# A change to a kernel

A Trainium2 kernel in raw Bass. Each change is traced through the code before it is run; then its result is given, and at the end why.

## The inputs

From the reference program:

~~~python
kernel_name = 'mk_seq_preln_d1_jaxref_r4_0c29ff'
_drawn_inputs = setup_inputs
def setup_inputs(seed: int=0):
    np.random.seed(seed)
    _w = jnp.asarray
    def _L0_attn_setup():
        import jax, jax.numpy as jnp
        import numpy as np
        B, S, D = (2, 512, 512)
        H, HD = (16, 128)
        RD = 64
        ND = HD - RD
        KVR, QR = (128, 256)
        BASE = 10000.0
        NEG = -1e+30
        def _apply_rope(t):
            half = RD // 2
            seq = t.shape[2]
            inv_freq = 1.0 / BASE ** (jnp.arange(half, dtype=jnp.float32) / half)
            ang = jnp.arange(seq, dtype=jnp.float32)[:, None] * inv_freq
            cos, sin = (jnp.cos(ang), jnp.sin(ang))
            t1, t2 = (t[..., :half], t[..., half:])
            return jnp.concatenate([t1 * cos - t2 * sin, t1 * sin + t2 * cos], axis=-1)
        key = jax.random.key(seed)
        ks = jax.random.split(key, 9)
        def w(k, shape):
            return jax.random.normal(k, shape, jnp.float32) * shape[0] ** (-0.5)
        return {'x': jax.random.normal(ks[0], (B, S, D), jnp.float32), 'Wq_down': w(ks[1], (D, QR)), 'Wq_up': w(ks[2], (QR, H * ND)), 'Wq_rope': w(ks[3], (QR, H * RD)), 'Wkv_down': w(ks[4], (D, KVR)), 'Wk_up': w(ks[5], (KVR, H * ND)), 'Wk_rope': w(ks[6], (D, H * RD)), 'Wv_up': w(ks[7], (KVR, H * HD)), 'Wo': w(ks[8], (H * HD, D))}
    _L0_attn_in = _L0_attn_setup()
    def _L0_ffn_setup():
        import jax, jax.numpy as jnp
        import numpy as np
        D_MODEL = 512
        D_EXPERT = 2048
        EPS = 1e-08
        def ternary_quant(w):
            scale = jnp.mean(jnp.abs(w)) + EPS
            q = jnp.clip(jnp.round(w / scale), -1.0, 1.0) * scale
            return w + jax.lax.stop_gradient(q - w)
        key = jax.random.key(seed)
        k_x, k_up, k_gate, k_down = jax.random.split(key, 4)
        std_in = 1.0 / np.sqrt(D_MODEL)
        std_exp = 1.0 / np.sqrt(D_EXPERT)
        return {'x': jax.random.normal(k_x, (4, 512, D_MODEL), dtype=jnp.float32), 'W_up': jax.random.normal(k_up, (D_EXPERT, D_MODEL), dtype=jnp.float32) * std_in, 'W_gate': jax.random.normal(k_gate, (D_EXPERT, D_MODEL), dtype=jnp.float32) * std_in, 'W_down': jax.random.normal(k_down, (D_MODEL, D_EXPERT), dtype=jnp.float32) * std_exp}
    _L0_ffn_in = _L0_ffn_setup()
    _d = {'L0_attn_x': _L0_attn_in['x'], 'L0_attn_Wq_down': _L0_attn_in['Wq_down'], 'L0_attn_Wq_up': _L0_attn_in['Wq_up'], 'L0_attn_Wq_rope': _L0_attn_in['Wq_rope'], 'L0_attn_Wkv_down': _L0_attn_in['Wkv_down'], 'L0_attn_Wk_up': _L0_attn_in['Wk_up'], 'L0_attn_Wk_rope': _L0_attn_in['Wk_rope'], 'L0_attn_Wv_up': _L0_attn_in['Wv_up'], 'L0_attn_Wo': _L0_attn_in['Wo'], 'L0_ffn_W_up': _L0_ffn_in['W_up'], 'L0_ffn_W_gate': _L0_ffn_in['W_gate'], 'L0_ffn_W_down': _L0_ffn_in['W_down']}
    _x0 = _d['L0_attn_x']
    _d['L0_attn_x'] = jax.random.normal(jax.random.fold_in(jax.random.key(seed), 1), (1, 2048, 512), dtype=_x0.dtype)
    del _x0
    return _d
def setup_inputs(seed=0):
    import zlib
    import numpy as np
    out = dict(_drawn_inputs(seed))
    spreads = {}
    factors = {}
    for name, (base, spread) in spreads.items():
        noise = np.random.default_rng([zlib.crc32(name.encode()), seed]).standard_normal(out[name].shape)
        drawn = base * np.exp(spread * noise) if base else spread * noise
        out[name] = jnp.asarray(drawn.astype(out[name].dtype))
    for name, factor in factors.items():
        out[name] = (out[name] * factor).astype(out[name].dtype)
    return out
~~~

## The kernel

This version passes the check below. Parts that the changes do not touch are left out, as marked.

~~~python
from contextlib import ExitStack
import numpy as np
import concourse.bass as bass
from concourse import mybir
ALU = mybir.AluOpType
ACT = mybir.ActivationFunctionType
AX_X = mybir.AxisListType.X
F32 = mybir.dt.float32
F32R = mybir.dt.float32r
BF16 = mybir.dt.bfloat16
P = 128
LN_EPS = 1e-5
QUANT_EPS = 1e-8
NEG = -1e30
ROPE_BASE = 10000.0
T, D = 2048, 512
H, HD, RD = 16, 128, 64
HALF = RD // 2
ND = HD - RD
QR, KVR = 256, 128
E = 2048
KD = D // P
KQ = QR // P
NT = T // P
CH = 512
NC = T // CH
PAIRS = H // 2
SCALE = float(HD) ** -0.5
def parts(hi, lo):
    return ((hi, hi), (hi, lo), (lo, hi))
def latents(nc, hbm, keep, xT, qlatT, kvT):
    ident, kv = keep["ident"], keep["kv"]
    NL = KQ + 1
    LAT0 = 2
    with ExitStack() as ctx:
        def sb(name, shape, dt=F32):
            return ctx.enter_context(nc.sbuf_tensor(name, shape, dt))
        def sem(name):
            return ctx.enter_context(nc.semaphore(name))
# ... lines 40 to 47 left out
        ps = ctx.enter_context(nc.psum_tensor("ps_lat", [P, 8, CH], F32))
# ... lines 49 to 59 left out
        wlat_hi_ready = sem("wlat_hi_ready")
        wlat_lo_ready = sem("wlat_lo_ready")
        lat_ready = sem("lat_ready")
        lat_hi_ready = sem("lat_hi_ready")
        lat_lo_ready = sem("lat_lo_ready")
        kv_hi_turned = sem("kv_hi_turned")
        kv_lo_turned = sem("kv_lo_turned")
# ... lines 67 to 72 stand in the diff
            sp.dma_start(ident[:], hbm["ident"]).then_inc(ident_loaded, 16)
            for q in range(4):
                sp.dma_start(x[:, 4 * q:4 * q + 4, :],
                             hbm["x"].rearrange("(t p) d -> p t d", p=P)[:, 4 * q:4 * q + 4, :]
                             ).then_inc(x_loaded[q], 16)
            sp.dma_start(w_raw[:, :, 0:QR],
                         hbm["Wq_down"].rearrange("(k p) n -> p k n", p=P)).then_inc(wlat_loaded, 16)
# ... lines 80 to 82 left out
        def _(dve):
# ... lines 84 to 90 left out
            nc.vector.tensor_scalar(std[:, :], mv[:, :, 1], LN_EPS, None, ALU.add).then_inc(var_ready, 1)
# ... lines 92 to 94 left out
            with dve.Fori(0, NT // 2) as i:
                for j in range(2):
                    t = 2 * i + j
                    nc.vector.tensor_scalar(xn[:, j, :], x[:, bass.ds(t, 1), :],
                                            mv[:, bass.ds(t, 1), 0], rstd[:, bass.ds(t, 1)],
                                            ALU.subtract, ALU.mult).then_inc(xn_ready, 1)
                for j in range(2):
                    cols = bass.ds((2 * i + j) * P, P)
                    dve.wait_ge(xt_hi_ready, j + 1)
                    nc.vector.tensor_tensor(xT[1][:, :, cols],
                                            ps[:, j, :].rearrange("p (k n) -> p k n", k=KD),
                                            xT[0][:, :, cols].bitcast(F32),
                                            ALU.subtract).then_inc(xt_lo_ready, 1)
                dve.sem_inc(xt_hi_ready, -2)
            dve.wait_ge(wlat_hi_ready, 1)
            nc.vector.tensor_tensor(w[1][:], w_raw[:], w[0][:].bitcast(F32),
                                    ALU.subtract).then_inc(wlat_lo_ready, 1)
# ... lines 112 to 119 stand in the diff
                nc.vector.tensor_copy(kv[1][:, 4 * b:4 * b + 4, :],
                                      ps[:, 4 + b, :].rearrange("p (t n) -> p t n", t=4))
        @block.scalar
        def _(act):
            act.wait_ge(var_ready, 1)
            nc.scalar.activation(std[:, :], std[:, :], ACT.Sqrt).then_inc(std_ready, 1)
            act.wait_ge(wlat_loaded, 32)
            nc.scalar.copy(w[0][:], w_raw[:]).then_inc(wlat_hi_ready, 1)
            with act.Fori(0, NT // 2) as i:
                for j in range(2):
                    act.wait_ge(xt_ready, j + 1)
                    nc.scalar.copy(xT[0][:, :, bass.ds((2 * i + j) * P, P)],
                                   ps[:, j, :].rearrange("p (k n) -> p k n", k=KD)).then_inc(xt_hi_ready, 1)
                act.sem_inc(xt_ready, -2)
# ... lines 134 to 140 stand in the diff
                nc.scalar.copy(kv[0][:, 4 * b:4 * b + 4, :],
                               ps[:, b, :].rearrange("p (t n) -> p t n", t=4))
        @block.tensor
        def _(pe):
            pe.wait_ge(ident_loaded, 16)
            pe.sem_inc(xt_lo_ready, 2)
            with pe.Fori(0, NT // 2) as i:
                for j in range(2):
                    pe.wait_ge(xn_ready, j + 1)
                    pe.wait_ge(xt_lo_ready, j + 1)
                    for k in range(KD):
                        last = nc.tensor.transpose(ps[:, j, k * P:(k + 1) * P],
                                                   xn[:, j, k * P:(k + 1) * P], ident[:, :])
                    last.then_inc(xt_ready, 1)
# ... lines 155 to 158 left out
            pe.sem_inc(lat_lo_ready, NL)
            with pe.Fori(0, NC) as c:
                for m in range(NL):
                    pe.wait_ge(lat_lo_ready, m + 1)
                    n = 0
                    for k in range(KD):
                        for a, b in parts(0, 1):
                            last = nc.tensor.matmul(ps[:, LAT0 + m, :], w[a][:, k, m * P:(m + 1) * P],
                                                    xT[b][:, k, bass.ds(c * CH, CH)],
                                                    start=(n == 0), stop=(n == 3 * KD - 1))
                            n += 1
                    last.then_inc(lat_ready, 1)
                pe.sem_inc(lat_lo_ready, -NL)
            pe.wait_ge(lat_lo_ready, NL)
            for b in range(NT // 4):
                for part, done in ((0, kv_hi_turned), (1, kv_lo_turned)):
                    for q in range(4):
                        t = 4 * b + q
                        last = nc.tensor.transpose(ps[:, 4 * part + b, q * P:(q + 1) * P],
                                                   kvT[part][:, t * P:(t + 1) * P].bitcast(F32), ident[:, :])
                    last.then_inc(done, 1)
def heads_inputs(nc, hbm, keep, xT, qlatT, kvT):
    ident = keep["ident"]
    ROT_Q, ROT_K, PLAIN_Q, PLAIN_K = 0, KQ, KQ + KD, 2 * KQ + KD
    NSL = 2 * KQ + KD + 1
    Q, K = 0, 1
    ROT = ((K, ROT_K, xT, KD), (Q, ROT_Q, qlatT, KQ))
    PLAIN = ((Q, PLAIN_Q, qlatT, KQ), (K, PLAIN_K, [z[:].rearrange("p (k n) -> p k n", k=1) for z in kvT], 1))
    PLAIN0, WV_BANK, WVO0 = 2, 4, 5
    with ExitStack() as ctx:
        def sb(name, shape, dt=F32):
            return ctx.enter_context(nc.sbuf_tensor(name, shape, dt))
        def sem(name):
            return ctx.enter_context(nc.semaphore(name))
# ... lines 193 to 200 left out
        by_cos = sb("by_cos", [P, 2, CH])
        by_sin = sb("by_sin", [P, 2, CH])
        rot_out = sb("rot_out", [P, 2, CH])
        plain_out = sb("plain_out", [P, 2, CH])
        ps = ctx.enter_context(nc.psum_tensor("ps_proj", [P, 8, CH], F32))
# ... lines 206 to 226 left out
        def load_weights(sp, pair):
            cols, heads = bass.ds(pair * P, P), bass.ds(pair * 2, 2)
            for name, s0, k in (("Wq_rope", ROT_Q, KQ), ("Wk_rope", ROT_K, KD),
                                ("Wq_up", PLAIN_Q, KQ), ("Wk_up", PLAIN_K, 1)):
# ... lines 231 to 236 left out
        def rotary_views(j, part, f):
            raw = w_raw[:, 0:PLAIN_Q, :].rearrange("p k (h f r) -> p k f h r", h=2, f=2)[:, :, f]
            put = w[j][part][:, 0:PLAIN_Q, :].rearrange("p k (f h r) -> p k f h r", h=2, f=2)[:, :, f]
            return put, raw
        def split_hi(j):
            for f in range(2):
                put, raw = rotary_views(j, 0, f)
                nc.scalar.copy(put, raw)
            nc.scalar.copy(wo[0][:], wo_raw[:])
            nc.scalar.copy(w[j][0][:, PLAIN_Q:NSL, :], w_raw[:, PLAIN_Q:NSL, :]).then_inc(w_hi_ready, 1)
        def split_lo(j):
            for f in range(2):
                put, raw = rotary_views(j, 1, f)
                nc.gpsimd.tensor_tensor(put, raw, rotary_views(j, 0, f)[0].bitcast(F32), ALU.subtract)
            nc.gpsimd.tensor_tensor(wo[1][:], wo_raw[:], wo[0][:].bitcast(F32), ALU.subtract)
            nc.gpsimd.tensor_tensor(w[j][1][:, PLAIN_Q:NSL, :], w_raw[:, PLAIN_Q:NSL, :],
                                    w[j][0][:, PLAIN_Q:NSL, :].bitcast(F32),
                                    ALU.subtract).then_inc(w_lo_ready, 1)
        block = ctx.enter_context(nc.Block())
        @block.sync
        def _(sp):
# ... lines 258 to 260 left out
            with sp.Fori(0, PAIRS // 2) as i:
                for j in range(2):
                    pair = 2 * i + j
                    following = sp.snap((pair + 1) % PAIRS)
                    for c in range(NC):
                        toks = slice(c * CH, (c + 1) * CH)
# ... lines 267 to 285 left out
        def _(act):
# ... lines 287 to 291 left out
            with act.Fori(0, PAIRS // 2) as i:
                for j in range(2):
                    for c in range(NC):
                        for g in range(2):
# ... lines 296 to 298 left out
                            nc.scalar.copy(plain_out[:, g, :], ps[:, PLAIN0 + g, :]).then_inc(plain_done, 1)
# ... lines 300 to 302 left out
                        if c == 2:
                            act.wait_ge(wv_turned, j + 1)
                            nc.scalar.copy(wvT[0][:], ps[:, WV_BANK, 0:2 * P].rearrange("p (h n) -> p h n", h=2)
# ... lines 306 to 309 left out
                    nc.scalar.copy(wvo_out[:], ps[:, WVO0:WVO0 + 2, :]).then_inc(wvo_copied, 1)
# ... lines 311 to 317 left out
        def _(pool):
# ... lines 319 to 323 left out
            with pool.Fori(0, PAIRS // 2) as i:
                for j in range(2):
                    for c in range(NC):
                        for g in range(2):
# ... lines 328 to 330 left out
                            nc.gpsimd.tensor_tensor(rot_out[:, g, :], by_cos[:, g, :], by_sin[:, g, :],
                                                    ALU.add).then_inc(rot_done, 1)
# ... lines 333 to 340 left out
        def _(dve):
            dve.wait_ge(tables_loaded, 32)
            half = P // 2
            with dve.Fori(0, PAIRS // 2) as i:
                for j in range(2):
                    for c in range(NC):
                        toks = slice(c * CH, (c + 1) * CH)
                        for g in range(2):
                            dve.wait_ge(rot_ready, PER_PAIR * j + 2 * c + g + 1)
                            nc.vector.tensor_tensor(by_cos[:, g, :], ps[:, g, :], cos[:, toks], ALU.mult)
                            nc.vector.tensor_tensor(by_sin[0:half, g, :], ps[half:P, g, :],
                                                    sin[half:P, toks], ALU.mult)
                            nc.vector.tensor_tensor(by_sin[half:P, g, :], ps[0:half, g, :],
                                                    sin[0:half, toks], ALU.mult).then_inc(multiplied, 1)
                        if c == 2:
                            dve.wait_ge(wv_hi_ready, j + 1)
                            nc.vector.tensor_tensor(wvT[1][:],
                                                    ps[:, WV_BANK, 0:2 * P].rearrange("p (h n) -> p h n", h=2),
                                                    wvT[0][:].bitcast(F32), ALU.subtract).then_inc(wv_lo_ready, 1)
# ... lines 360 to 362 left out
        def _(pe):
            pe.sem_inc(rot_bank_free, 2)
            pe.sem_inc(plain_bank_free, 2)
            with pe.Fori(0, PAIRS // 2) as i:
                for j in range(2):
                    pe.wait_ge(w_lo_ready, j + 1)
                    def product(bank, first, right, slices, toks):
                        n = 0
                        for k in range(slices):
                            for a, b in parts(0, 1):
                                mm = nc.tensor.matmul(ps[:, bank, :], w[j][a][:, first + k, :],
# ... lines 374 to 377 left out
                    for c in range(NC):
                        toks = slice(c * CH, (c + 1) * CH)
# ... lines 380 to 383 left out
                        if c == 2:
                            pe.wait_ge(w_lo_ready, j + 2)
                            for h in range(2):
                                last = nc.tensor.transpose(ps[:, WV_BANK, h * P:(h + 1) * P],
                                                           wv_raw[:, h, :], ident[:, :])
                            last.then_inc(wv_turned, 1)
# ... lines 390 to 395 left out
                    for h in range(2):
                        for n, (a, b) in enumerate(parts(0, 1)):
                            last = nc.tensor.matmul(ps[:, WVO0 + h, :], wvT[a][:, h, :], wo[b][:, h, :],
                                                    start=(n == 0), stop=(n == 2))
                    last.then_inc(wvo_ready, 1)
                pe.sem_inc(w_lo_ready, -2)
                pe.sem_inc(rot_bank_free, -2 * PER_PAIR)
                pe.sem_inc(plain_bank_free, -2 * PER_PAIR)
                pe.sem_inc(wv_lo_ready, -2)
QCH = 256
# ... lines 406 to 412 stand in the diff
    return [(k, min(PIECE, keys - k)) for k in range(0, keys, PIECE)]
def attention_plan():
    steps = [(u, s) for u in range(UNITS) for s in range(u % UPH + 1)]
    first = [steps.index((u, 0)) for u in range(UNITS)]
    in_turn = {}
    for u in range(UNITS):
        n = u % UPH + 1
# ... lines 420 to 437 stand in the diff
            if n + 1 < len(steps) and n + 1 not in first:
                plan.append(("turn", n + 1, *steps[n + 1]))
            if softmax:
                plan.append(softmax.pop(0))
            if k or len(todo) == 1:
                share = -(-len(score) // (len(todo) - k))
                plan += score[:share]
                score = score[share:]
            plan.append(("values", n, *steps[n]))
            if out:
                plan.append(out.pop(0))
            if n + 1 == len(steps) or n + 1 in first:
                plan.append(("sums", steps[n][0]))
        plan += softmax + score + out
        j, c = divmod(g // TPU, UPH)
        k = TPU * (c - 2) + g % TPU
        if j < 2 and 0 <= k < SPLITS:
            plan.append(("split", j, k))
    return plan
def attention(nc, hbm, keep):
    y, kv, ident = keep["y"], keep["kv"], keep["ident"]
    plan = attention_plan()
    tile_pieces = [(u, t, p) for u in range(UNITS) for t in range(TPU) for p in range(len(pieces(u % UPH)))]
    NPIECES = len(tile_pieces)
    NSTEPS = sum(e[0] == "values" for e in plan)
    piece_no = {x: n for n, x in enumerate(tile_pieces)}
    with ExitStack() as ctx:
        def sb(name, shape, dt=F32):
            return ctx.enter_context(nc.sbuf_tensor(name, shape, dt))
        def sem(name):
            return ctx.enter_context(nc.semaphore(name))
        k_raw, q_raw, w_raw = sb("k_raw", [P, T]), sb("q_raw", [P, T]), sb("wvo_raw", [P, D])
        k = [[sb(f"k_{n}{j}", [P, T], F32R) for n in ("hi", "lo")] for j in range(2)]
        q = [[sb(f"q_{n}{j}", [P, T], F32R) for n in ("hi", "lo")] for j in range(2)]
        w = [[sb(f"wvo_{n}{j}", [P, D], F32R) for n in ("hi", "lo")] for j in range(2)]
# ... lines 473 to 487 stand in the diff
        mask_loaded = sem("mask_loaded")
        mask_ready = sem("mask_ready")
        k_loaded, q_loaded, w_loaded = sem("k_loaded"), sem("q_loaded"), sem("wvo_loaded")
        raw_free = sem("raw_free")
        split_hi_ready = sem("split_hi_ready")
        split_ready = sem("split_ready")
        scores_ready = sem("scores_ready")
        max_done = sem("max_done")
        bias_ready = sem("bias_ready")
# ... lines 497 to 502 stand in the diff
        o_lo_ready = sem("o_lo_ready")
# ... lines 504 to 509 stand in the diff
                sp.dma_start(raw[0:ND, :], hbm["plainT"][n, pr, ND * head:ND * (head + 1), :]).then_inc(done, 16)
                for f in range(2):
                    r = P // 2 * f + HALF * head
                    sp.dma_start(raw[ND + HALF * f:ND + HALF * (f + 1), :],
                                 hbm["rotT"][n, pr, r:r + HALF, :]).then_inc(done, 16)
            sp.dma_start(w_raw[:], hbm["wvo"].rearrange("(q h p) n -> q h p n", h=2, p=P)[pr, head, :, :]
                         ).then_inc(w_loaded, 16)
        def split_views(j, n):
# ... lines 518 to 520 left out
            cols = slice(n % NC * CH, (n % NC + 1) * CH)
            return raw[:, cols], hi[:, cols], lo[:, cols]
        def split_hi(act, j, n, heads_before):
# ... lines 524 to 526 left out
            raw, hi, _ = split_views(j, n)
            nc.scalar.copy(hi, raw).then_inc(split_hi_ready, 1)
        def split_lo(pool, j, n, before):
            pool.wait_ge(split_hi_ready, before + n + 1)
            raw, hi, lo = split_views(j, n)
            nc.gpsimd.tensor_tensor(lo, raw, hi.bitcast(F32), ALU.subtract).then_inc(split_ready, 1)
        block = ctx.enter_context(nc.Block())
        @block.sync
        def _(sp):
            sp.dma_start(mask_raw[:], hbm["mask"]).then_inc(mask_loaded, 16)
# ... lines 537 to 547 left out
        def _(pool):
# ... lines 549 to 559 left out
        def _(act):
            act.wait_ge(mask_loaded, 16)
            nc.scalar.copy(mask[:], mask_raw[:])
            nc.scalar.copy(identb[:], ident[:]).then_inc(mask_ready, 1)
# ... lines 564 to 568 left out
            with act.Fori(0, PAIRS) as i:
                for kind, *args in plan:
                    if kind == "split":
                        j, n = args
                        split_hi(act, 1 - j, n, j)
                    if kind == "exp":
                        u, t, p = args
                        n = piece_no[u, t, p]
# ... lines 577 to 584 stand in the diff
                        act.wait_ge(turn_ready, n + 1)
                        nc.scalar.copy(turned[0][:, n % 2], ps_turn[:, n % 2]).then_inc(turned_hi_ready, 1)
                    if kind == "sums":
                        u, = args
                        act.wait_ge(o_ready, u + 1)
                        nc.scalar.copy(o[0][:, u % 2, :], ps_o[:, u % 2, 0:QCH]).then_inc(o_hi_ready, 1)
                act.sem_inc(k_loaded, -96)
                act.sem_inc(q_loaded, -96)
                act.sem_inc(w_loaded, -32)
                act.sem_inc(bias_ready, -TPU * UNITS)
                act.sem_inc(turn_ready, -NSTEPS)
                act.sem_inc(o_ready, -UNITS)
        @block.vector
# ... lines 598 to 627 stand in the diff
                    if kind == "sums":
                        u, = args
                        dve.wait_ge(o_hi_ready, u + 1)
                        nc.vector.tensor_tensor(o[1][:, u % 2, :], ps_o[:, u % 2, 0:QCH],
                                                o[0][:, u % 2, :].bitcast(F32), ALU.subtract).then_inc(o_lo_ready, 1)
                    if kind == "out":
# ... lines 634 to 646 stand in the diff
                        row = TPU * (u % UPH) + t
# ... lines 648 to 654 stand in the diff
                dve.sem_inc(share_done, -2 * UNITS)
# ... lines 656 to 691 stand in the diff
                                key = (2 * s + kb) * P
                                last = nc.tensor.transpose(ps_turn[:, n % 2, kb, t * P:(t + 1) * P],
                                                           probs[:, u % 2, t, key:key + P], ident[:])
# ... lines 695 to 711 stand in the diff
                        u, t = args
                        if t == 0:
                            pe.wait_ge(o_lo_ready, u + 1)
                        pe.wait_ge(out_added, TPU * u + t + 1)
                        for m, (x, z) in enumerate(parts(0, 1)):
                            last = nc.tensor.matmul(ps_o[:, u % 2, :], o[x][:, u % 2, t * P:(t + 1) * P], w[u // UPH][z][:],
                                                    start=(m == 0), stop=(m == 2))
# ... lines 719 to 724 stand in the diff
ET = E // P
QUARTERS = 4
def ternary_weights(nc, hbm, keep, ffn):
    y, ident = keep["y"], keep["ident"]
    wT, scale, mv, rstd = ffn["wT"], ffn["scale"], ffn["mv"], ffn["rstd"]
    QW = D * E // P // QUARTERS
    sources = (hbm["W_up"].rearrange("(r p) n -> p r n", p=P),
               hbm["W_gate"].rearrange("(r p) n -> p r n", p=P),
               hbm["W_down"].rearrange("(r p) n -> p r n", p=P))
    with ExitStack() as ctx:
        def sb(name, shape, dt=F32):
            return ctx.enter_context(nc.sbuf_tensor(name, shape, dt))
        def sem(name):
            return ctx.enter_context(nc.semaphore(name))
# ... lines 739 to 741 left out
        total = sb("abs_total", [P, 3])
        bound = sb("bound", [P, 3, 2])
        ones = sb("ones", [P, P])
        identb = sb("identb3", [P, P], BF16)
        bn = sb("bn3", [P, 2, 6])
        std = sb("std3", [P, NT])
        ps_turn = ctx.enter_context(nc.psum_tensor("ps_signs", [P, 4, 2 * CH], BF16))
        ps_sum = ctx.enter_context(nc.psum_tensor("ps_abs", [P, CH], F32))
# ... lines 750 to 764 left out
        block = ctx.enter_context(nc.Block())
        @block.sync
        def _(sp):
# ... lines 768 to 775 left out
        def _(pool):
            nc.gpsimd.memset(ones[:], 1.0).then_inc(ones_ready, 1)
        @block.scalar
        def _(act):
            nc.scalar.copy(identb[:], ident[:]).then_inc(identb_ready, 1)
# ... lines 781 to 790 left out
            for m in range(3):
                for q in range(QUARTERS):
                    if m < 2:
                        abs_sum(m + 1, q)
                    for b in range(4):
                        act.wait_ge(signs_turned, 16 * m + 4 * q + b + 1)
                        turned = ps_turn[:, b, 0:CH]
                        if m < 2:
                            put = wT[m][:, b, q * CH:(q + 1) * CH]
                        else:
                            put = wT[m][:, 4 * b:4 * b + 4, q * P:(q + 1) * P]
                            turned = turned.rearrange("p (e n) -> p e n", e=4)
                        nc.scalar.copy(put, turned).then_inc(signs_copied, 1)
# ... lines 804 to 807 left out
        def _(dve):
# ... lines 809 to 813 left out
            nc.vector.tensor_scalar(std[:], mv[:, :, 1], LN_EPS, None, ALU.add).then_inc(var_ready, 1)
            dve.wait_ge(std_ready, 1)
            nc.vector.reciprocal(rstd[:], std[:])
            for m in range(3):
                dve.wait_ge(abs_summed, m + 1)
                nc.vector.tensor_reduce(total[:, m:m + 1], ps_sum[:, 4 * m:4 * m + 4], AX_X, ALU.add
                                        ).then_inc(scale_done, 1)
                dve.wait_ge(scale_done, 3 * m + 1)
                nc.vector.tensor_scalar(scale[:, m:m + 1], total[:, m:m + 1], 1.0 / (D * E), QUANT_EPS,
                                        ALU.mult, ALU.add).then_inc(scale_done, 1)
                dve.wait_ge(scale_done, 3 * m + 2)
                nc.vector.tensor_scalar(bound[:, m, 0:1], scale[:, m:m + 1], 0.5, None, ALU.mult)
                nc.vector.tensor_scalar(bound[:, m, 1:2], scale[:, m:m + 1], -0.5, None, ALU.mult
                                        ).then_inc(scale_done, 1)
                dve.wait_ge(scale_done, 3 * m + 3)
                for q in range(QUARTERS):
# ... lines 830 to 836 left out
                    nc.vector.scalar_tensor_tensor(signs[:, n % 2, :], raw[m % 2][:, q, :], bound[:, m, 0:1], below,
                                                   ALU.is_gt, ALU.subtract).then_inc(signs_ready, 1)
        @block.tensor
        def _(pe):
            pe.wait_ge(ones_ready, 1)
            pe.wait_ge(identb_ready, 1)
            for m in range(3):
# ... lines 844 to 846 left out
                for q in range(QUARTERS):
                    n = QUARTERS * m + q
                    pe.wait_ge(signs_ready, n + 1)
                    for b in range(4):
                        if n:
                            pe.wait_ge(signs_copied, 4 * (n - 1) + b + 1)
                        for r in range(4):
                            at = (r * D + b * P) if m < 2 else (4 * b + r) * P
                            last = nc.tensor.transpose(ps_turn[:, b, r * P:(r + 1) * P],
                                                       signs[:, n % 2, at:at + P], identb[:])
                        last.then_inc(signs_turned, 1)
def feed_forward(nc, hbm, keep, ffn, out):
    y, ident = keep["y"], keep["ident"]
    wT, scale, mv, rstd = ffn["wT"], ffn["scale"], ffn["mv"], ffn["rstd"]
    UP, GATE, DOWN = range(3)
    TC = CH // P
    NORM_AT = {2 + 3 * t: t for t in range(TC)}
    with ExitStack() as ctx:
        def sb(name, shape, dt=F32):
            return ctx.enter_context(nc.sbuf_tensor(name, shape, dt))
        def sem(name):
            return ctx.enter_context(nc.semaphore(name))
        xn = sb("xn3", [P, 2, D])
        hT = [sb(f"hT_{n}", [P, 2, KD, CH], F32R) for n in ("hi", "lo")]
        gated = sb("gated", [P, CH])
        hidden = sb("hidden", [P, CH])
        hid = [sb(f"hidden_{n}", [P, 2, CH], F32R) for n in ("hi", "lo")]
        result = sb("result", [P, TC, D])
        ps_acc = ctx.enter_context(nc.psum_tensor("ps_acc", [P, TC, D], F32))
        ps_up = ctx.enter_context(nc.psum_tensor("ps_up", [P, 2, CH], F32))
        ps_gate = ctx.enter_context(nc.psum_tensor("ps_gate", [P, CH], F32))
        ps_turn = ctx.enter_context(nc.psum_tensor("ps_turn3", [P, D], F32))
# ... lines 879 to 892 left out
        block = ctx.enter_context(nc.Block())
        def h_tile(part, slot, t):
            return hT[part][:, bass.ds(slot, 1), :, t * P:(t + 1) * P]
        def turned():
            return ps_turn[:].rearrange("p (k n) -> p k n", k=KD)
        @block.vector
        def _(dve):
            def normalise(chunk, t):
                row = bass.ds(chunk * TC + t, 1)
                nc.vector.tensor_scalar(xn[:, t % 2, :], y[:, row, :], mv[:, row, 0], rstd[:, row],
                                        ALU.subtract, ALU.mult).then_inc(xn_ready, 1)
            def h_low(slot, t, count):
                dve.wait_ge(h_hi_ready, count)
                nc.vector.tensor_tensor(h_tile(1, slot, t), turned(), h_tile(0, slot, t).bitcast(F32),
                                        ALU.subtract).then_inc(h_lo_ready, 1)
# ... lines 908 to 913 left out
            with dve.Fori(0, NC) as i:
                following, slot = dve.snap((i + 1) % NC), dve.snap((i + 1) % 2)
                for e in range(ET):
# ... lines 917 to 920 left out
                    nc.vector.scalar_tensor_tensor(hidden[:], ps_gate[:], scale[:, GATE:GATE + 1], gated[:],
                                                   ALU.mult, ALU.mult).then_inc(hidden_ready, 1)
                    dve.wait_ge(hid_hi_ready, e + 1)
                    nc.vector.tensor_tensor(hid[1][:, e % 2, :], hidden[:], hid[0][:, e % 2, :].bitcast(F32),
                                            ALU.subtract).then_inc(hid_lo_ready, 1)
                    if e in NORM_AT:
                        h_low(slot, NORM_AT[e], NORM_AT[e] + 1)
                for t in range(TC):
# ... lines 929 to 931 left out
                    nc.vector.scalar_tensor_tensor(result[:, t, :], ps_acc[:, t, :], scale[:, DOWN:DOWN + 1],
                                                   y[:, bass.ds(i * TC + t, 1), :].rearrange("p a n -> p (a n)"),
                                                   ALU.mult, ALU.add).then_inc(result_ready, 1)
# ... lines 935 to 942 left out
        def _(sp):
# ... lines 944 to 951 left out
        def _(act):
            def h_high(slot, t, count):
                act.wait_ge(turn_ready, count)
                nc.scalar.copy(h_tile(0, slot, t), turned()).then_inc(h_hi_ready, 1)
# ... lines 956 to 958 left out
            with act.Fori(0, NC) as i:
                slot = act.snap((i + 1) % 2)
                for e in range(ET):
                    act.wait_ge(up_ready, e + 1)
                    nc.scalar.activation(gated[:], ps_up[:, e % 2, :], ACT.Silu, scale=scale[:, UP:UP + 1]
                                         ).then_inc(silu_ready, 1)
                    act.wait_ge(hidden_ready, e + 1)
                    nc.scalar.copy(hid[0][:, e % 2, :], hidden[:]).then_inc(hid_hi_ready, 1)
# ... lines 967 to 972 left out
        def _(pe):
            def turn(t):
                pe.wait_ge(xn_ready, t + 1)
                for k in range(KD):
                    last = nc.tensor.transpose(ps_turn[:, k * P:(k + 1) * P],
                                               xn[:, t % 2, k * P:(k + 1) * P], ident[:])
                last.then_inc(turn_ready, 1)
            def down(e):
                pe.wait_ge(hid_lo_ready, e + 1)
                for t in range(TC):
                    if e == 0:
                        pe.wait_ge(acc_free, t + 1)
                    for part in range(2):
                        last = nc.tensor.matmul(ps_acc[:, t, :], hid[part][:, e % 2, t * P:(t + 1) * P],
                                                wT[DOWN][:, e, :], start=(e == 0 and part == 0),
                                                stop=(e == ET - 1 and part == 1))
                    if e == ET - 1:
                        last.then_inc(acc_ready, 1)
# ... lines 991 to 994 left out
            with pe.Fori(0, NC) as i:
                slot = pe.snap(i % 2)
                pe.wait_ge(h_lo_ready, TC)
                for e in range(ET):
                    for m, bank, ready in ((UP, ps_up[:, e % 2, :], up_ready), (GATE, ps_gate[:], gate_ready)):
# ... lines 1000 to 1002 left out
                        for kk in range(KD):
                            for part in range(2):
                                last = nc.tensor.matmul(bank, wT[m][:, kk, e * P:(e + 1) * P],
# ... lines 1006 to 1008 left out
                        last.then_inc(ready, 1)
# ... lines 1010 to 1018 left out
def program(nc, hbm, out):
# ... lines 1020 to 1022 left out
    def sb(owner, name, shape, dt=F32):
        return owner.enter_context(nc.sbuf_tensor(name, shape, dt))
    def two(owner, name, shape):
        return [sb(owner, f"{name}_{n}", shape, F32R) for n in ("hi", "lo")]
    with ExitStack() as ctx:
        keep = {"ident": sb(ctx, "ident", [P, P])}
        place = nc.sbuf_base
        keep["y"] = sb(ctx, "y", [P, NT, D])
        qlatT = [nc.alloc_sbuf_tensor_at(f"qlatT_{n}", [P, KQ, T], F32R, offset=place + i * KQ * T * 4)
                 for i, n in enumerate(("hi", "lo"))]
        with ExitStack() as c1:
            keep["kv"] = two(c1, "kv", [P, NT, KVR])
# ... lines 1035 to 1039 left out
        ffn = {"wT": [sb(ctx, f"wT_{n}", shape, F32R) for n, shape in
                      (("up", [P, KD, E]), ("gate", [P, KD, E]), ("down", [P, ET, D]))],
               "scale": sb(ctx, "scale", [P, 3]), "mv": sb(ctx, "mv3", [P, NT, 2]), "rstd": sb(ctx, "rstd3", [P, NT])}
        ternary_weights(nc, hbm, keep, ffn)
        feed_forward(nc, hbm, keep, ffn, out)
def constants():
# ... lines 1046 to 1050 left out
    query = np.arange(QCH).reshape(TPU, P).T[:, :, None]
    mask = np.where(np.arange(QCH)[None, None, :] > query, np.float32(NEG), np.float32(0.0)).astype(np.float32)
    return {"ident": np.eye(P, dtype=np.float32), "mask": mask, "cos": cos, "sin": sin}
NAMES = ("x", "Wq_down", "Wq_up", "Wq_rope", "Wkv_down", "Wk_up", "Wk_rope", "Wv_up", "Wo", "W_up", "W_gate", "W_down")
def kernel(**inputs):
# ... lines 1056 to 1059 left out
    for name in NAMES:
        a = np.ascontiguousarray(inputs[f"L0_{'ffn' if name in ('W_up', 'W_gate', 'W_down') else 'attn'}_{name}"])
# ... lines 1062 to 1069 left out
~~~

## The check

Each version is built for the chip and then run in the instruction-level simulator with its race detector on. The run must end, and the outputs must be finite and agree with the reference within bounds. A version can fail by a data race, a semaphore race, a deadlock, NaN or inf, wrong values, a read of memory that it has not written, or a refusal by the build. The simulator fills memory that was never written with NaN and refuses most reads of bytes that still belong to an earlier tile.

## Change 1, to the kernel above

~~~diff
--- before.py
+++ after.py
@@ -67,6 +67,8 @@
         def lat(dst, m, c):
             cols = bass.ds(c * CH, CH)
             return qlatT[dst][:, m, cols] if m < KQ else kvT[dst][:, cols]
+        def lat_scale(m):
+            return SCALE if m < KQ else 1.0
         block = ctx.enter_context(nc.Block())
         @block.sync
         def _(sp):
@@ -112,8 +114,9 @@
             with dve.Fori(0, NC) as c:
                 for m in range(NL):
                     dve.wait_ge(lat_hi_ready, m + 1)
-                    nc.vector.tensor_tensor(lat(1, m, c), ps[:, LAT0 + m, :], lat(0, m, c).bitcast(F32),
-                                            ALU.subtract).then_inc(lat_lo_ready, 1)
+                    nc.vector.scalar_tensor_tensor(lat(1, m, c), ps[:, LAT0 + m, :], lat_scale(m),
+                                                   lat(0, m, c).bitcast(F32), ALU.mult,
+                                                   ALU.subtract).then_inc(lat_lo_ready, 1)
                 dve.sem_inc(lat_hi_ready, -NL)
             for b in range(NT // 4):
                 dve.wait_ge(kv_lo_turned, b + 1)
@@ -134,7 +137,8 @@
             with act.Fori(0, NC) as c:
                 for m in range(NL):
                     act.wait_ge(lat_ready, m + 1)
-                    nc.scalar.copy(lat(0, m, c), ps[:, LAT0 + m, :]).then_inc(lat_hi_ready, 1)
+                    nc.scalar.activation(lat(0, m, c), ps[:, LAT0 + m, :], ACT.Copy,
+                                         scale=lat_scale(m)).then_inc(lat_hi_ready, 1)
                 act.sem_inc(lat_ready, -NL)
             for b in range(NT // 4):
                 act.wait_ge(kv_hi_turned, b + 1)
@@ -406,7 +410,8 @@
 TPU = QCH // P
 UPH = T // QCH
 UNITS = 2 * UPH
-PIECE = 1024
+PIECE = CH
+RING = 4
 SPLITS = 2 * NC + 1
 def pieces(c):
     keys = (c + 1) * QCH
@@ -420,18 +425,17 @@
         for s in range(n):
             in_turn.setdefault(2 * u + 3 + (s >= (n + 1) // 2), []).append(first[u] + s)
     plan = []
-    for g in range(TPU * UNITS + 4):
+    for g in range(TPU * UNITS + 5):
         todo = in_turn.get(g, [])
         score, softmax, out = [], [], []
         if g < TPU * UNITS:
             u, t = divmod(g, TPU)
-            score = [("scores", u, t, p, b) for p, (_, keys) in enumerate(pieces(u % UPH))
-                     for b in range(-(-keys // CH))]
+            score = [("scores", u, t, p) for p in range(len(pieces(u % UPH)))]
         if 0 < g <= TPU * UNITS:
             u, t = divmod(g - 1, TPU)
             softmax = [("exp", u, t, p) for p in range(len(pieces(u % UPH)))]
-        if g >= 5 and g % 2 == 1:
-            out = [("out", (g - 5) // 2, t) for t in range(TPU)]
+        if g >= 5:
+            out = [("out", *divmod(g - 5, TPU))]
         if todo and todo[0] in first:
             plan.append(("turn", todo[0], *steps[todo[0]]))
         for k, n in enumerate(todo):
@@ -473,15 +477,15 @@
         probs = sb("probs", [P, 2, TPU, T])
         turned = [sb(f"turned_{n}", [P, 2, 2, QCH], F32R) for n in ("hi", "lo")]
         o = [sb(f"o_{n}", [P, 2, QCH], F32R) for n in ("hi", "lo")]
-        negmax = sb("negmax", [P, 2, 2])
+        negmax = sb("negmax", [P, 2, RING])
         bias = sb("bias", [P, 2, TPU])
-        sums = sb("sums", [P, 4, TPU, 2])
+        sums = sb("sums", [P, 4, TPU, RING])
         total = sb("total", [P, 2, TPU])
         share = sb("share", [P, 2, TPU])
         mask_raw = sb("mask_raw", [P, TPU, QCH])
         mask = sb("mask", [P, TPU, QCH], BF16)
         identb = sb("identb", [P, P], BF16)
-        ps_scores = ctx.enter_context(nc.psum_tensor("ps_scores", [P, 2, PIECE], F32))
+        ps_scores = ctx.enter_context(nc.psum_tensor("ps_scores", [P, RING, PIECE], F32))
         ps_turn = ctx.enter_context(nc.psum_tensor("ps_turn", [P, 2, 2, QCH], F32))
         ps_o = ctx.enter_context(nc.psum_tensor("ps_o", [P, 2, D], F32))
         y_loaded = sem("y_loaded")
@@ -497,6 +501,7 @@
         exp_done = sem("exp_done")
         turn_ready = sem("turn_ready")
         turned_hi_ready = sem("turned_hi_ready")
+        turned_hi_told = sem("turned_hi_told")
         turned_lo_ready = sem("turned_lo_ready")
         o_ready = sem("o_ready")
         o_hi_ready = sem("o_hi_ready")
@@ -504,6 +509,8 @@
         out_ready = sem("out_ready")
         share_done = sem("share_done")
         out_added = sem("out_added")
+        def bias_of(u, t):
+            return bias[:, u % 2, t:t + 1]
         def load_head(sp, pair, head):
             pr = bass.ds(pair, 1)
             for n, raw, done in ((1, k_raw, k_loaded), (0, q_raw, q_loaded)):
@@ -577,8 +584,8 @@
                         first_key, keys = pieces(u % UPH)[p]
                         act.wait_ge(bias_ready, TPU * u + t + 1)
                         nc.scalar.activation(probs[:, u % 2, t, first_key:first_key + keys],
-                                             ps_scores[:, n % 2, 0:keys], ACT.Exp,
-                                             bias=bias[:, u % 2, t:t + 1], scale=SCALE,
+                                             ps_scores[:, n % RING, 0:keys], ACT.Exp,
+                                             bias=bias_of(u, t),
                                              accum_out=sums[:, u % 4, t, p:p + 1]).then_inc(exp_done, 1)
                     if kind == "turn":
                         n, u, s = args
@@ -598,30 +605,26 @@
         def _(dve):
             dve.wait_ge(y_loaded, 64)
             with dve.Fori(0, PAIRS) as i:
+                maxima = 0
                 for kind, *args in plan:
                     if kind == "scores":
-                        u, t, p, b = args
+                        u, t, p = args
                         tile = pieces(u % UPH)
-                        keys = tile[p][1]
-                        if (b + 1) * CH < keys:
-                            continue
                         n = piece_no[u, t, p]
-                        g = (TPU * u + t) % 2
                         dve.wait_ge(scores_ready, n + 1)
-                        nc.vector.tensor_reduce(negmax[:, g, p:p + 1], ps_scores[:, n % 2, 0:keys], AX_X, ALU.max,
-                                                negate=True).then_inc(max_done, 1)
-                        if p + 1 < len(tile):
-                            continue
-                        dve.wait_ge(max_done, n + 1)
-                        if len(tile) == 1:
-                            nc.vector.tensor_scalar(bias[:, u % 2, t:t + 1], negmax[:, g, 0:1], SCALE, None,
-                                                    ALU.mult).then_inc(bias_ready, 1)
-                        else:
-                            nc.vector.tensor_scalar(bias[:, u % 2, t:t + 1], negmax[:, g, 0:1], negmax[:, g, 1:2],
-                                                    SCALE, ALU.min, ALU.mult).then_inc(bias_ready, 1)
+                        whole = len(tile) == 1
+                        put = bias_of(u, t) if whole else negmax[:, t, p:p + 1]
+                        nc.vector.tensor_reduce(put, ps_scores[:, n % RING, 0:tile[p][1]], AX_X, ALU.max,
+                                                negate=True).then_inc(bias_ready if whole else max_done, 1)
+                        if p + 1 == len(tile) and not whole:
+                            maxima += len(tile)
+                            dve.wait_ge(max_done, maxima)
+                            nc.vector.tensor_reduce(bias_of(u, t), negmax[:, t, 0:len(tile)], AX_X, ALU.min
+                                                    ).then_inc(bias_ready, 1)
                     if kind == "turn":
                         n, u, s = args
                         dve.wait_ge(turned_hi_ready, n + 1)
+                        dve.sem_inc(turned_hi_told, 1)
                         nc.vector.tensor_tensor(turned[1][:, n % 2], ps_turn[:, n % 2],
                                                 turned[0][:, n % 2].bitcast(F32),
                                                 ALU.subtract).then_inc(turned_lo_ready, 1)
@@ -634,13 +637,8 @@
                         u, t = args
                         dve.wait_ge(out_ready, TPU * u + t + 1)
                         if t == 0:
-                            total_of = sums[:, u % 4, :, 0]
-                            if len(pieces(u % UPH)) > 1:
-                                nc.vector.tensor_tensor(total[:, u % 2, :], sums[:, u % 4, :, 0], sums[:, u % 4, :, 1],
-                                                        ALU.add).then_inc(share_done, 1)
-                                total_of = total[:, u % 2, :]
-                            else:
-                                nc.vector.tensor_copy(total[:, u % 2, :], total_of).then_inc(share_done, 1)
+                            nc.vector.tensor_reduce(total[:, u % 2, :], sums[:, u % 4, :, 0:len(pieces(u % UPH))],
+                                                    AX_X, ALU.add).then_inc(share_done, 1)
                             dve.wait_ge(share_done, 2 * u + 1)
                             nc.vector.reciprocal(share[:, u % 2, :], total[:, u % 2, :]).then_inc(share_done, 1)
                             dve.wait_ge(share_done, 2 * u + 2)
@@ -648,7 +646,7 @@
                         nc.vector.scalar_tensor_tensor(y[:, row, :], ps_o[:, u % 2, :], share[:, u % 2, t:t + 1], y[:, row, :],
                                                        ALU.mult, ALU.add).then_inc(out_added, 1)
                 dve.sem_inc(scores_ready, -NPIECES)
-                dve.sem_inc(max_done, -NPIECES)
+                dve.sem_inc(max_done, -maxima)
                 dve.sem_inc(turned_hi_ready, -NSTEPS)
                 dve.sem_inc(o_hi_ready, -UNITS)
                 dve.sem_inc(out_ready, -TPU * UNITS)
@@ -656,36 +654,33 @@
         @block.tensor
         def _(pe):
             pe.wait_ge(mask_ready, 1)
-            pe.sem_inc(exp_done, 2)
+            pe.sem_inc(exp_done, RING)
             pe.sem_inc(turned_lo_ready, 2)
             pe.sem_inc(out_added, 1)
             with pe.Fori(0, PAIRS) as i:
                 for kind, *args in plan:
                     if kind == "scores":
-                        u, t, p, b = args
+                        u, t, p = args
                         j, c = divmod(u, UPH)
                         n = piece_no[u, t, p]
                         first_key, keys = pieces(c)[p]
                         row = TPU * c + t
-                        if (c, t, p, b) == (0, 0, 0, 0):
+                        if (c, t, p) == (0, 0, 0):
                             pe.wait_ge(split_ready, SPLITS * (j + 1))
-                        if b == 0:
-                            pe.wait_ge(exp_done, n + 1)
-                        k0, k1 = b * CH, min((b + 1) * CH, keys)
-                        diagonal = first_key + k1 == (c + 1) * QCH
+                        pe.wait_ge(exp_done, n + 1)
+                        diagonal = first_key + keys == (c + 1) * QCH
                         for m, (x, z) in enumerate(parts(0, 1)):
-                            last = nc.tensor.matmul(ps_scores[:, n % 2, k0:k1], q[j][x][:, row * P:(row + 1) * P],
-                                                    k[j][z][:, first_key + k0:first_key + k1],
+                            last = nc.tensor.matmul(ps_scores[:, n % RING, 0:keys], q[j][x][:, row * P:(row + 1) * P],
+                                                    k[j][z][:, first_key:first_key + keys],
                                                     start=(m == 0), stop=(m == 2 and not diagonal))
                         if diagonal:
-                            last = nc.tensor.matmul(ps_scores[:, n % 2, k1 - QCH:k1], identb[:], mask[:, t, :],
+                            last = nc.tensor.matmul(ps_scores[:, n % RING, keys - QCH:keys], identb[:], mask[:, t, :],
                                                     start=False, stop=True)
-                        if k1 == keys:
-                            last.then_inc(scores_ready, 1)
+                        last.then_inc(scores_ready, 1)
                     if kind == "turn":
                         n, u, s = args
                         if s == 0:
-                            pe.wait_ge(exp_done, 2 + piece_no[u, TPU - 1, len(pieces(u % UPH)) - 1] + 1)
+                            pe.wait_ge(exp_done, RING + piece_no[u, TPU - 1, len(pieces(u % UPH)) - 1] + 1)
                         pe.wait_ge(turned_lo_ready, n + 1)
                         for kb in range(2):
                             for t in range(TPU):
@@ -695,17 +690,18 @@
                         last.then_inc(turn_ready, 1)
                     if kind == "values":
                         n, u, s = args
-                        pe.wait_ge(turned_lo_ready, 2 + n + 1)
                         if s == 0:
                             pe.wait_ge(out_added, 1 + max(TPU * (u - 1), 0))
-                        m, count = 0, 3 * 2
-                        for kb in range(2):
-                            for x, z in parts(0, 1):
-                                last = nc.tensor.matmul(ps_o[:, u % 2, 0:QCH], kv[x][:, 2 * s + kb, :],
-                                                        turned[z][:, n % 2, kb, :],
-                                                        start=(s == 0 and m == 0),
-                                                        stop=(s == u % UPH and m == count - 1))
-                                m += 1
+                        products = [(x, z, kb) for x, z in ((0, 0), (1, 0), (0, 1)) for kb in range(2)]
+                        for m, (x, z, kb) in enumerate(products):
+                            if m == 0:
+                                pe.wait_ge(turned_hi_told, n + 1)
+                            if z and kb == 0:
+                                pe.wait_ge(turned_lo_ready, 2 + n + 1)
+                            last = nc.tensor.matmul(ps_o[:, u % 2, 0:QCH], kv[x][:, 2 * s + kb, :],
+                                                    turned[z][:, n % 2, kb, :],
+                                                    start=(s == 0 and m == 0),
+                                                    stop=(s == u % UPH and m == len(products) - 1))
                         if s == u % UPH:
                             last.then_inc(o_ready, 1)
                     if kind == "out":
@@ -719,6 +715,7 @@
                         last.then_inc(out_ready, 1)
                 pe.sem_inc(split_ready, -2 * SPLITS)
                 pe.sem_inc(exp_done, -NPIECES)
+                pe.sem_inc(turned_hi_told, -NSTEPS)
                 pe.sem_inc(turned_lo_ready, -NSTEPS)
                 pe.sem_inc(o_lo_ready, -UNITS)
                 pe.sem_inc(out_added, -TPU * UNITS)
~~~

### Trace

1. The hunks in order.
 - `latents`: adds `lat_scale`. The DVE low part becomes `scalar_tensor_tensor`, and the ACT high part becomes `activation` with Copy and a scale. Both touch qlatT, kvT and ps_lat banks 2 to 4.
 - Constants: `PIECE` goes from 1024 to 512, and `RING = 4` is new.
 - `attention_plan`: score entries lose `b`, there is one "out" per g, and the range grows to TPU*UNITS + 5.
 - Buffers: negmax is [P,2,4], sums is [P,4,2,4], ps_scores is [P,4,512]. The semaphore `turned_hi_told` and the helper `bias_of` are new.
 - ACT exp: ring index `n % RING`, and no scale.
 - DVE: maxima go straight into bias or through negmax with a second reduce. `turned_hi_told` is raised on each turn, the row total is one reduce, and the reset of `max_done` is `-maxima`.
 - PE: preload of 4 on `exp_done`, one group per piece. The values product is reordered, with two waits. `turned_hi_told` is reset.

2. Scaling. The high part is the rounded SCALE*ps, and the low part is `(ps * lat_scale) - hi`. Does the factor reach K? ROT_K reads xT and PLAIN_K reads kvT, and `lat_scale(2)` is 1.0 for the kv slice. Only Q is scaled, and the rotary products are linear, so scores arrive scaled. Dropping `scale=SCALE` and the SCALE factor of bias matches. The mask of -1e30 still makes exp zero. DVE takes one PSUM tensor (ps) and one SBUF tensor, within the Trainium skill's PSUM page limit of one PSUM tensor input. The values are sound.

3. PSUM. ps_scores is 4*512*4 = 8 KiB, or 4 banks, as 2*1024*4 was. ps_turn takes 2 banks and ps_o takes 2, for a total of 8. Each piece is one bank. The diagonal piece has 256 or 512 keys, so `keys - QCH:keys` is 0:256 or 256:512, inside the bank. This is fine.

4. Piece counts. `pieces(c)` covers (c+1)*256 keys in units of 512: c=0,1 give 1; c=2,3 give 2; c=4,5 give 3; c=6,7 give 4. The widest index is 3, and the last axes of negmax and sums hold 4. Units 0 to 5 have two tiles each: 2+2+4+4+6+6 = 24 pieces. Unit 6, tile 0 therefore starts at n = 24 and holds n = 24 to 27.

5. Ring semaphore. `pe.sem_inc(exp_done, RING)` gives 4, and `pe.wait_ge(exp_done, n + 1)` needs n-3 exps, so exps 0 to n-4 are complete. That protects bank n % 4. DVE's read of that bank is also covered, since the exp waits `bias_ready`, which follows the tile's maxima. No data hazard arises here. The wait does tie PE's plan position to ACT's. Can PE need an exp that ACT reaches only after something that PE issues later?

6. Plan shape. Unit u has n = u%8+1 steps. At g = 2u+3 the todo list has (n+1)//2 steps, and at g = 2u+4 it has n//2. At each k one exp of tile g-1 is popped. Scores start at k=1 (or at k=0 when the list has one entry), with `share = -(-len(score) // (len(todo) - k))`. Leftover exps are appended after the loop by `plan += softmax + score + out`. With X pieces in tile g-1, score p of tile g needs exp index p-4+X of tile g-1.

7. Early trips.
 - g=3 (u=0): X=1, the index is negative.
 - g=5 and g=6 (u=1): X=2 and S=2, negative.
 - g=8 (u=2): one entry, X=2, S=3; p=2 needs exp 0, which is popped before the scores.
 - g=9 and g=10 (u=3): two entries, X=3, S=3; p=2 needs exp 1, popped at k=1 before the scores.
 - g=11 (u=4): three entries, X=3, S=3; k=1 emits p=0,1 (needs exp 0) and k=2 emits p=2 (needs exp 1).
 All of these close.

8. Middle trip g=12. The todo list is unit 4, s=3 and s=4: n=5, and `s >= 3` selects two steps. The scores are tile (6,0) with 4 pieces, and the softmax list is tile (5,1) with 3 pieces.
 - k=0: turn of step s=4, exp (5,1,0), no scores, values s=3.
 - k=1: `n + 1` is in `first`, so no turn. Then exp (5,1,1). Share = ceil(4/1) = 4, so scores (6,0,0) to (6,0,3). Then values s=4, the "out" entry for (3,1), and "sums" 4.
 - After the loop: exp (5,1,2).

9. Numbers at that spot. Score (6,0,3) is n = 27, so PE waits `exp_done >= 28`, which is 4 + 24 exps. Piece 23 is exp (5,1,2). Everything before it gives at most 4 + 23 = 27. ACT walks the same list in order and reaches "sums" 4 before exp (5,1,2). There it runs `act.wait_ge(o_ready, u + 1)`, that is, >= 5. Units 0 to 3 gave 4. The fifth comes from `if s == u % UPH: last.then_inc(o_ready, 1)` in values (4, s=4), which PE issues after score (6,0,3). PE waits for ACT's exp 23, and ACT waits for PE's values. Could another line raise either semaphore? In the printed lines only exp raises `exp_done`, apart from the preload and the reset, and only values raises `o_ready`. The cycle is closed within the first trip of `Fori(0, PAIRS)`.

10. Was this cycle there before the change? With 1024-key pieces, tile (5,1) had 2 pieces and tile (6,0) had 2. The ring of 2 made score p need exp p, and both exps were popped by k=1. So the former order had no such cycle. Finer pieces leave a third exp after "sums".

11. Remaining places, semaphores first. `maxima` counts only multi-piece maxima, and each wait equals the running count, so `-maxima` resets exactly. `turned_hi_told` is raised by DVE after its wait on `turned_hi_ready` and is reset by its waiter, PE; its counts are NSTEPS on both sides.

12. Reuse. Slot n%2 of `turned` is rewritten by ACT for n+2 only after PE's transposes of n+2, which follow values n; the Trainium skill's TensorE page states that matmuls complete in order. Bias slot (u%2, t) is rewritten four tiles later. By then exps 0 to n-4 are finished, and at least three pieces lie between, so the old tile's exps are done. "out" (u,t) falls at g = 2u+t+5, after "sums" u at or before 2u+4. The last one, at g=36, lies within range(37). `values` of unit u+1 at g=2u+5 needs outs through (u-1,1), placed at g=2u+4. No further fault is found.

13. Weighing. Arithmetic, bank use and slot reuse hold. The cycle at g=12 does not depend on timing: engines follow fixed queues, and exp 23 sits behind a wait that only a later PE instruction meets. It comes before any output is written. The forecast is a deadlock in attention, with PE at score piece 27 and ACT at the "sums" of unit 4.

Verdict before the run: it deadlocks (chance of passing: 3 in 100).

### Result

The version deadlocked.

~~~text
DeadlockException: Deadlock detected!
simulate(): machine quiescent with 42 timeline(s) still parked — deadlock:
  core 0 I-1414: parked on SemWait { wait: SyncWait { sync_type: semaphore, id: 149, ant_name: Some("split_hi_ready"), wait_mode: sem_ge_imm, wait_value: Some(9), wait_reg: None }, receive_overhead_ns: 35 }
  core 0 I-1558: parked on SemWait { wait: SyncWait { sync_type: semaphore, id: 159, ant_name: Some("o_ready"), wait_mode: sem_ge_imm, wait_value: Some(5), wait_reg: None }, receive_overhead_ns: 8 }
[cut]
~~~

## Trying a fix

Step 9 found it: `o_ready` at 5 is ACT's "sums" 4, ahead of exp 23, which score 27 needs before PE's values. `split_hi_ready` at 9 likely waits on ACT's split at the end of g=12. The plan must place all exps a score needs before it.

~~~diff
--- before.py
+++ after.py
@@ -442,6 +442,7 @@
             if n + 1 < len(steps) and n + 1 not in first:
                 plan.append(("turn", n + 1, *steps[n + 1]))
-            if softmax:
-                plan.append(softmax.pop(0))
+            exps = -(-len(softmax) // (len(todo) - k))
+            plan += softmax[:exps]
+            softmax = softmax[exps:]
             if k or len(todo) == 1:
                 share = -(-len(score) // (len(todo) - k))
~~~

At g=12 the exps now fall 2 and 1, so exp 23 precedes score 27. The tightest trips have four exps and four scores: with three entries, exps total 2, 3, 4 against scores 0, 2, 4; with four, 1, 2, 3, 4 against 0, 2, 3, 4. Every needed exp comes first. Earlier exps use probabilities of a finished unit and biases from the previous trip. Counts and space stay unchanged; a hidden fault in unrun attention code is the main risk. Chance of passing: 88 in 100.

The patched version passed the check.

The patched version passed, so the even split of the exps ends this deadlock in the simulator; it was not run on a chip. It cures the fault by moving exps ahead of the scores, with waits, ring and counts unchanged. It gives up the even spacing of one exp per pass: at g=12 exp (5,1,1) moves before values s=3, which no score needs. The same lines also mend g=14, 28 and 30. The try's sentence that the plan must place all exps a score needs before it is stricter than the rule: in change 1 at g=13, score piece 31 stands before exp 27, yet no cycle arises, because ACT meets no wait before exp 27 on PE work behind that score.

## Why change 1 failed

The deciding rule comes from the code: PE and ACT walk one plan in order, so ACT must reach the exp that a score needs without first waiting on PE work that stands after that score. Before the change, tiles of at most two pieces had both exps placed by k=1, ahead of the scores and of "sums". The Trainium skill's page on debugging hangs lists unsatisfiable semaphore waits as a cause of hangs, so a chip would hang too (not run).

The trace in hindsight. The forecast was right, and steps 8 to 10 decided it. One detail of step 8 is false: it places 'the "out" entry for (3,1)' after values s=4 at k=1. `out` holds one entry, popped at k=0 after values s=3; the cycle is unchanged. Step 12's "No further fault is found" missed the same cycle at g=14: score (7,0,3), piece 35, needs exp 31, which stood after "sums" 5, and that waits on values (5, s=5) behind the score. The same positions recur at g=28 and g=30. The patched version keeps the scaling, maxima and `turned_hi_told` code, so its pass settles those doubts for the simulator. Step 9 looked only at printed lines for what raises `exp_done` and `o_ready`; the report of ACT's wait on `o_ready` at 5 and the pass of the patch agree with it.

To carry over. When a change splits work into smaller pieces over a ring of buffers, recount for every position of the shared plan that the release each piece waits for stands before it, or that the releasing engine meets no earlier wait on work queued behind that piece.
